# A change to a kernel

A Trainium2 kernel in raw Bass. Each change is traced through the code before it is run; then its result is given, and at the end why.

## The inputs

From the reference program:

~~~python
kernel_name = 'mk_sandwich_d1_jaxref_r8_d59c61'
~~~

The reference program's inputs, by name, type and shape:

~~~text
L0_attn_inputs: float32 [2, 1024, 128]
L0_attn_ln1_g: float32 [128]
L0_attn_ln1_b: float32 [128]
L0_attn_Wq: float32 [128, 16, 8]
L0_attn_Wk: float32 [128, 16, 8]
L0_attn_Wv: float32 [128, 16, 8]
L0_attn_Whq: float32 [16, 8, 32]
L0_attn_Whk: float32 [16, 8, 32]
L0_attn_Wo: float32 [16, 8, 128]
L0_attn_ln2_g: float32 [128]
L0_attn_ln2_b: float32 [128]
L0_attn_W1: float32 [128, 512]
L0_attn_b1: float32 [512]
L0_attn_W2: float32 [512, 128]
L0_attn_b2: float32 [128]
L0_ffn_ln1_w: float32 [4, 128]
L0_ffn_ln2_w: float32 [4, 128]
L0_ffn_wq: float32 [4, 128, 1024]
L0_ffn_wk: float32 [4, 128, 256]
L0_ffn_wv: float32 [4, 128, 256]
L0_ffn_wo: float32 [4, 1024, 128]
L0_ffn_wr: float32 [4, 128, 8]
L0_ffn_wg: float32 [4, 8, 128, 256]
L0_ffn_wu: float32 [4, 8, 128, 256]
L0_ffn_wd: float32 [4, 8, 256, 128]
~~~

## The kernel

This version passes the check below. Parts that the changes do not touch are left out, as marked.

~~~python
from contextlib import ExitStack
import numpy as np
import concourse.bass as bass
from concourse import mybir
F32 = mybir.dt.float32
F32R = mybir.dt.float32r
BF16 = mybir.dt.bfloat16
ALU = mybir.AluOpType
ACT = mybir.ActivationFunctionType
AX = mybir.AxisListType
P = 128
B, SEQ, D = 2, 1024, 128
TPB = SEQ // P
NT = B * TPB
H1, F1, NB, MLP = 16, 8, 32, 512
HG = 4
NG1 = H1 // HG
MCH = MLP // P
CLUSTER = 0.1
L, NH, NKV, HD, FF, E = 4, 16, 4, 64, 256, 8
GQ = NH // NKV
WE = 2 * FF + 2 * D
TRI = [t * (t + 1) // 2 for t in range(TPB + 1)]
NEG = -1.0e9
CH = 512
NCH = SEQ // CH
TPC = TPB // NCH
HEADS = NKV * B
WG = GQ * HD + 2 * HD
def max_pieces(t):
    keys = (t + 1) * P
    return [(h, k0, min(k0 + CH, keys)) for h in range(GQ) for k0 in range(0, keys, CH)]
PIECES = [sum(len(max_pieces(i)) for i in range(t)) for t in range(TPB + 1)]
N_MAX2 = PIECES[TPB]
N_MAXED = N_MAX2 + 1
N_RING = 4
def ring_order():
    order = [("P", 0, c, u) for c in range(NCH) for u in range(3)]
    for n in range(HEADS):
        for c in range(NCH):
            order += [("M", n, t, m) for t in range(c * TPC, (c + 1) * TPC) for m in range(len(max_pieces(t)))]
            order += [("J", n, c)]
            if n + 1 < HEADS:
                order += [("P", n + 1, c, u) for u in range(3)]
    return order
RING = ring_order()
SLOT = {item: i for i, item in enumerate(RING)}
assert len(RING) % N_RING == 0
STEPS = [(t, kt) for t in range(TPB) for kt in range(t + 1)]
def planned(plan, priority, handover, late=0, narrow="", switch=0):
    missing = {key: len(set(after)) for key, (_, after) in plan.items()}
    users = {}
    for key, (_, after) in plan.items():
        for a in set(after):
            users.setdefault(a, []).append(key)
    end, free, ready, order = {}, {}, {}, {engine: [] for engine in ("tensor", "scalar", "vector", "gpsimd", "sync", "land")}
    def seen(a, engine):
        if a[0] == engine or "land" in (a[0], engine):
            return end[a]
        return end[a] + handover + late * (a[0] == "tensor")
    def arrive(key):
        ready[key] = max([0] + [seen(a, key[0]) for a in plan[key][1]])
    def start(key):
        if key[0] == "land":
            return ready[key]
        before = order["tensor"][-1][0] if order["tensor"] else "S"
        turn = key[0] == "tensor" and narrow and (key[1][0] in narrow) != (before in narrow)
        return max(ready[key], free.get(key[0], 0) + switch * bool(turn))
    for key in plan:
        if not missing[key]:
# ... lines 71 to 84 left out
    def stage(engine, name, cost, *after):
        plan[engine, name] = (cost, [a for a in after if a])
# ... lines 87 to 116 left out
CLUSTER_PREPARE = cluster_order(False, True)
CLUSTER_BOTH = cluster_order(True, True)
CLUSTER_ATTEND = cluster_order(True, False)
def attention_order():
    plan = {}
    def stage(engine, name, cost, *after):
        plan[engine, name] = (cost, [a for a in after if a])
    def step(g):
        return (g // TRI[TPB], *STEPS[g % TRI[TPB]])
    for g in range(HEADS * TRI[TPB]):
        n, t, kt = step(g)
        T = n * TPB + t
        def back(engine, what, k):
            return (engine, (what, *step(g - k))) if g >= k else None
        def tile(engine, what, k):
            return (engine, (what, *divmod(T - k, TPB))) if T >= k else None
# ... lines 133 to 146 left out
    for j in range(NT // 2):
        stage("tensor", ("W", j), 1300, ("scalar", ("W", j - 4)) if j >= 4 else None, ("tensor", ("W", j - 1)) if j else None,
              ("tensor", ("P", 0, j // 4, 2)))
        stage("scalar", ("W", j), 600, ("tensor", ("W", j)))
    last = {}
    def then(engine, name, cost, *after):
        kind = engine, name[0]
        stage(engine, name, cost, last.get(kind), *after)
        last[kind] = engine, name
    for i, item in enumerate(RING):
        what, n, *part = item
        free = RING[i - N_RING] if i >= N_RING else None
        turn = [("tensor", RING[i - 1]) if i else None, free and ("scalar" if free[0] == "J" else "vector", free)]
        if what == "P":
            c, u = part
            older = (n, c - 1) if c else (n - 1, NCH - 1) if n else None
            stage("tensor", item, 675, *turn)
            then("vector", item, 1400, ("tensor", item), older and (("gpsimd", ("L", *older, u)) if u < 2 else ("vector", ("K", *older))))
            then("gpsimd", ("A", n, c, u), 1320, ("land", ("R", n, c)))
            attended = ("tensor", ("S", n - B, *((TPC - 1, TPC - 1) if u < 2 and c == 0 else (TPB - 1, TPB - 1)))) if n >= B else None
            then("scalar", ("H", n, c, u), 640 * (1 + (u == 2)), ("gpsimd", ("A", n, c, u)), older and ("land", ("Q", *older)), attended)
            if u < 2:
                then("gpsimd", ("L", n, c, u), 1320, ("scalar", ("H", n, c, u)), older and ("land", ("Q", *older)))
                continue
            then("vector", ("K", n, c), 700, ("scalar", ("H", n, c, u)))
            stage("sync", ("R", n, c), 2500, ("vector", item), older and ("gpsimd", ("A", *older, 2)))
            stage("land", ("R", n, c), 3400, ("sync", ("R", n, c)))
            stage("sync", ("Q", n, c, 0), 3400, ("scalar", ("H", n, c, 1)))
            stage("sync", ("Q", n, c, 1), 2300, ("gpsimd", ("L", n, c, 1)), ("sync", ("Q", n, c, 0)))
            stage("land", ("Q", n, c), 4000, ("sync", ("Q", n, c, 1)))
        elif what == "M":
            t, m = part
            _, k0, k1 = max_pieces(t)[m]
            stage("tensor", item, max(200, (k1 - k0) / 2.3) + 100 * (k1 == (t + 1) * P), ("land", ("Q", n, t // TPC)),
                  ("vector", ("K", n, t // TPC)), *turn)
            then("vector", item, 80 + 1.04 * (k1 - k0), ("tensor", item), ("tensor", ("J", n - 1, t // TPC)) if n else None)
        else:
            c = part[0]
            if c:
                then("vector", ("X", n), 150, last["vector", "M"])
            stage("tensor", item, 200, ("vector", ("X", n)) if c else last["vector", "M"], *turn)
            then("scalar", item, 280, ("tensor", item), ("land", ("J", n - 1, c)) if n else None)
            stage("sync", item, 560, ("scalar", item), ("sync", ("J", *((n, 0) if c else (n - 1, 1)))) if n or c else None)
            stage("land", item, 1800, ("sync", item))
    return planned(plan, "WKHRQJAXLDOVSPM", 150, 150, "VD", 110)
LAYER = attention_order()
def ds(i, n=1):
    return bass.ds(i, n)
class Norm:
    def __init__(self, sem, name, kind, eps, src, out, turned=None):
        self.square = None
        self.kind, self.eps, self.src, self.out, self.turned = kind, eps, src, out, turned
        self.vec, self.act, self.ten = sem(name + "_vec"), sem(name + "_act"), sem(name + "_ten")
        self.centred = 6 if kind == "ln" else 0
        self.var_ready = self.centred + 5
        self.out_ready = self.centred + 10
        self.steps_vec = self.out_ready + (0 if turned is None else (8 if turned == "split" else 4))
        self.steps_act = 5 + (4 if turned == "split" else 0)
        self.steps_ten = 4 if turned else 0
    def full(self, c):
        return self.out_ready + ([1, 2, 4, 6][c] if self.turned == "split" else c + 1)
def program(nc, x_in, ln1_g, ln1_b, Wq, Wk, Wv, Whq, Whk, Wo, ln2_g, ln2_b, W1, b1, W2, b2,
            f_ln1, f_ln2, wq, wk, wv, wo, wr, wg, wu, wd, cos_in, sin_in, out):
    with ExitStack() as ctx:
        def sem(name):
            return ctx.enter_context(nc.semaphore(name))
        def sb(name, shape, dt=F32, where=ctx):
            return where.enter_context(nc.sbuf_tensor(name, shape, dt))
        psA = ctx.enter_context(nc.psum_tensor("psA", [P, 6, 512], F32))
        psS, psM = psA[:, 0:4, :], psA[:, 4:6, :]
        psO = [ctx.enter_context(nc.psum_tensor(f"psO{i}", [P, 512], F32)) for i in range(2)]
        psG, psC, acc = psA[:, 0:3, :], psA[:, 3, :], [psO[0][:, :], psO[1][:, :], psA[:, 4, :], psA[:, 5, :]]
        psS1, psM1 = psA[:, 0:3, :], psA[:, 3:6, :]
        ring = [psA[:, i, :] for i in range(2, 6)]
# ... lines 221 to 231 left out
        identb = sb("identb", [P, P], BF16)
# ... lines 233 to 293 left out
        maskq = sb("maskq", [P, P], BF16, where=second)
# ... lines 295 to 297 left out
        ks = [sb(f"ks_{b}", [P, 2, SEQ], F32R, where=second) for b in range(B)]
        vv = [outer[:, :, :].rearrange("p t d -> p (t d)").rearrange("p (t n) -> p t n", t=TPB),
              sb("vv_1", [P, TPB, NKV * HD], where=second)]
        mxp = sb("mxp", [P, 2, GQ * TPC], where=second)
        mxq = sb("mxq", [P, NCH, GQ * TPC], where=second)
        mrow2 = [sb(f"mrow2_{c}", [GQ * TPC, P], F32R, where=second) for c in range(NCH)]
# ... lines 304 to 328 left out
        qs1 = [sb(f"qs1_{b}", [P, NCH, GQ, CH], F32R, where=attn_only) for b in range(B)]
# ... lines 330 to 350 left out
        kept = nc.dram_tensor("outer_kept", (P, NT * D), F32, kind="Internal").ap()
# ... lines 352 to 358 left out
        s_smn = sem("cluster_normed")
        s_v32c, s_v32 = sem("v32_constants"), sem("v32_filled")
        s_tmc, s_tmh, s_tml = sem("stack1_constants"), sem("stack1_high"), sem("stack1_low")
        s_tt1, s_st, s_stv = sem("stacks1_turned"), sem("q_stack1_stored"), sem("k_stack1_stored")
        s_mm1, s_mr1, s_mt1, s_mc1 = sem("max1_scores"), sem("max1_taken"), sem("max1_turned"), sem("max1_copied")
        s_row, s_w2 = sem("max1_in_stack"), sem("mlp_weights_loaded")
        s_qk1, s_ex1, s_pv1 = sem("scores1"), sem("exp1"), sem("pv1")
        s_oc1, s_ot1, s_on1 = sem("out1_copied"), sem("out1_turned"), sem("out1_normed")
        s_a1t, s_a1s, s_wo1, s_wo1x = sem("attn1_turned"), sem("attn1_stored"), sem("wo1_in_psum"), sem("wo1_added")
        s_up1, s_re1, s_dn1, s_dx1 = sem("up1_in_psum"), sem("relu1"), sem("down1_in_psum"), sem("down1_added")
        s_r1, s_r2 = sem("outer1_updated"), sem("outer2_updated")
        s_cs2, s_cs1, s_c2l = sem("constants2_made"), sem("constants1_zeroed"), sem("constants2_loaded")
        s_aw, s_ew = sem("attention_weights_loaded"), sem("expert_weights_loaded")
        s_wsh, s_wsl = sem("attention_weights_high"), sem("attention_weights_low")
        s_ksp, s_tb, s_tbs = sem("outer_kept"), sem("tables_turned"), sem("tables_stored")
        s_vp, s_vs = sem("values_in_psum"), sem("values_stored")
        s_pj, s_rp, s_rot = sem("qk2_in_psum"), sem("rope_products"), sem("rope_halves_swapped")
        s_ad, s_hi, s_lo, s_kl, s_dup = sem("roped"), sem("stack2_high"), sem("q_stack2_low"), sem("k_stack2_low"), sem("stacks2_stored")
        s_ms, s_mr, s_jt, s_mc, s_rw = (sem("max2_scores"), sem("max2_taken"), sem("max2_turned"), sem("max2_copied"),
                                        sem("max2_in_stack"))
        s_qk, s_ex, s_su, s_pv = sem("scores2"), sem("exp2"), sem("probabilities_summed"), sem("pv2")
        s_dn, s_rd, s_at, s_wo, s_wx = (sem("denominator_in_psum"), sem("denominator_inverted"),
                                        sem("attention_normed"), sem("wo2_in_psum"), sem("wo2_added"))
        s_cl1, s_cl2 = sem("clipped_after_attention"), sem("clipped_after_experts")
        s_rl, s_rv, s_re = sem("router_logits_in_psum"), sem("router_steps"), sem("router_exp")
        s_eh, s_el = sem("expert_weights_high"), sem("expert_weights_low")
        s_gu, s_si, s_hf, s_hh, s_hl = (sem("gate_up_in_psum"), sem("silu"), sem("hidden_full"),
                                        sem("hidden_high"), sem("hidden_low"))
        s_cb, s_hc, s_se = sem("routing_weights_in_psum"), sem("hidden_weighted"), sem("expert_selected")
        s_cz = sem("routing_rows_zeroed")
        s_ct, s_cth, s_ctl = sem("routing_weights_turned"), sem("routing_weights_high"), sem("routing_weights_low")
        s_yd, s_yc, s_yt, s_yx = sem("down2_in_psum"), sem("experts_copied"), sem("experts_turned"), sem("experts_added")
        N_ROUTE = 19
        N_UNIT = 8
        AHEAD = 3
        PV_FREE = 2 * TPB + 2
        N_CS2 = 10 + E + 5
        def norm_vector(v, n, run=0, gain=None, bias=None, start=()):
            for s, value in start:
                v.wait_ge(s, value)
            base, k = run * n.steps_vec, 0
            abase, tbase = run * n.steps_act, run * n.steps_ten
            def done(ins):
                nonlocal k
                k += 1
                ins.then_inc(n.vec, 1)
            def own():
                v.wait_ge(n.vec, base + k)
            x = n.src
            if n.kind == "ln":
                done(nc.vector.tensor_reduce(tot[:, :], n.src[:, :, :], AX.X, ALU.add))
                own()
                done(nc.vector.tensor_scalar(mean[:, :], tot[:, :], 1.0 / D, None, ALU.mult))
                own()
                for c in range(4):
# ... lines 414 to 425 left out
            for c in range(4):
                ts = slice(4 * c, 4 * c + 4)
                done(nc.vector.tensor_tensor(n.out[:, ts, :], x[:, ts, :], rstd[:, ts].unsqueeze(2).broadcast_to([P, 4, D]), ALU.mult))
            def whole(c, dst):
                v.wait_ge(n.ten, tbase + c + 1)
                if bias is None:
                    done(nc.vector.tensor_scalar(dst, psM[:, c % 2, :], gain, None, ALU.mult))
                else:
                    done(nc.vector.tensor_scalar(dst, psM[:, c % 2, :], gain, bias, ALU.mult, ALU.add))
            def low(c):
                v.wait_ge(n.act, abase + 6 + c)
                done(nc.vector.tensor_tensor(xl[:, c * 512:(c + 1) * 512], xw[:, c % 2, :],
                                             xh[:, c * 512:(c + 1) * 512], ALU.subtract))
# ... lines 439 to 466 left out
        def norm_tensor(t, n, run=0):
            vbase = run * n.steps_vec
            for c in range(4):
                t.wait_ge(n.vec, vbase + n.out_ready - 3 + c)
                if c >= 2:
                    t.wait_ge(n.vec, vbase + n.full(c - 2))
                for i in range(4):
                    ins = nc.tensor.transpose(psM[:, c % 2, i * P:(i + 1) * P], normed[:, 4 * c + i, :], ident[:, :])
                ins.then_inc(n.ten, 1)
        block = ctx.enter_context(nc.Block())
        @block.sync
        def _(sp):
# ... lines 479 to 491 left out
            for m in range(MCH):
                sp.dma_start(b1c[:, m:m + 1], b1[m * P:(m + 1) * P].rearrange("(p a) -> p a", a=1)).then_inc(s_w1, 16)
            sp.dma_start(b2r[:, :], b2.rearrange("(a d) -> a d", a=1).broadcast_to([P, D])).then_inc(s_w1, 16)
            with sp.Fori(0, NG1) as g:
                for b in range(B):
# ... lines 497 to 509 left out
            def expert_weights(l, e):
                sp.wait_ge(s_el, l * E + e + 1)
                sp.dma_start(est[:, 0:FF], wg[ds(l), ds(e), :, :].rearrange("a e d n -> (a e d) n")).then_inc(s_ew, 16)
                sp.dma_start(est[:, FF:2 * FF], wu[ds(l), ds(e), :, :].rearrange("a e d n -> (a e d) n")).then_inc(s_ew, 16)
                for f in range(2):
                    sp.dma_start(est[:, 2 * FF + f * D:2 * FF + (f + 1) * D],
                                 wd[ds(l), ds(e), f * P:(f + 1) * P, :].rearrange("a e p d -> (a e p) d")).then_inc(s_ew, 16)
            with sp.Fori(0, L) as l:
                sp.wait_ge(s_cl1, l + 1)
                sp.dma_start(wst[:, :, 0:GQ * HD], wq[ds(l), :, :].rearrange("a d (g n) -> (a d) g n", g=NKV)).then_inc(s_aw, 16)
                for j in range(2):
                    k0 = (GQ + j) * HD
                    sp.dma_start(wst[:, :, k0:k0 + HD], wk[ds(l), :, :].rearrange("a d (g n) -> (a d) g n", g=NKV)).then_inc(s_aw, 16)
                sp.dma_start(wvst[:, :], wv[ds(l), :, :].rearrange("a d n -> (a d) n")).then_inc(s_aw, 16)
                for g in range(NKV):
# ... lines 525 to 531 left out
                for what, n, c, *part in LAYER["sync"]:
                    b, u = n % B, (l * HEADS + n) * NCH + c
                    if what == "R":
                        sp.wait_ge(s_rp, 6 * u + 6)
                        for k in range(4):
                            to, of = k * 32, (k ^ 1) * 32
                            sp.dma_start(rbp[to:to + 32, :, :], rb[of:of + 32, :, :]).then_inc(s_rot, 16)
                    elif what == "Q" and part[0] == 0:
                        sp.wait_ge(s_hi, 4 * u + 2)
                        for e in range(2):
                            for r in range(2):
                                sp.dma_start(qs1[b][r * HD:(r + 1) * HD, c, e:GQ:2, :].bitcast(F32),
                                             qt[e * HD:(e + 1) * HD, :, :].bitcast(F32)).then_inc(s_dup, 16)
                    elif what == "Q":
                        sp.wait_ge(s_lo, 2 * u + 2)
                        for e in range(2):
                            sp.dma_start(qs2[b][HD:P, c, e:GQ:2, :].bitcast(F32),
                                         qlt[e * HD:(e + 1) * HD, :, :].bitcast(F32)).then_inc(s_dup, 16)
                    elif what == "J":
                        sp.wait_ge(s_mc, u + 1)
                        sp.dma_start(qs2[b][0:1, c, :, :].bitcast(F32).rearrange("a h (t n) -> a (h t) n", t=TPC),
                                     mrow2[c][:, :].bitcast(F32)).then_inc(s_rw, 16)
                with sp.Fori(2, E) as e:
                    expert_weights(l, e)
            sp.wait_ge(s_cl1, L + 1)
            sp.dma_start(outer[:, :, :].rearrange("p t d -> p (t d)"), kept).then_inc(s_x, 16)
            sp.wait_ge(s_r2, 1)
            sp.dma_start(out.rearrange("b (t p) d -> p (b t) d", p=P), outer[:, :, :]).then_inc(s_out, 16)
            sp.wait_ge(s_out, 16)
        N_GAIN = 16 * (4 + 3)
        N_W1 = 16 * (2 * L + 2 + MCH + 2 * H1)
        N_AW = 16 * (5 + 4 * NKV)
        @block.gpsimd
        def _(g_):
            g = nc.gpsimd
            g_.sem_inc(s_su, 4)
            g_.sem_inc(s_hl, 4)
            g.memset(bd[:, :, :], 0.0).then_inc(s_const, 1)
            g.memset(ident[:, :], 0.0).then_inc(s_cs1, 1)
            g_.wait_ge(s_cs1, 1)
# ... lines 572 to 581 left out
            for u in range(2 * NT):
                dst = (qb, kb)[u // NT][:, u % NT, :].rearrange("p (h n) -> p h n", h=H1)
                g_.wait_ge(s_smb, 2 * u + 2)
                g.tensor_tensor(dst, dst, smr[:, u % 2, :].unsqueeze(2).broadcast_to([P, H1, NB]), ALU.mult).then_inc(s_smn, 1)
            g_.wait_ge(s_v32c, 2)
            g_.wait_ge(s_qkv_sb, NT)
# ... lines 588 to 594 left out
            g_.wait_ge(s_r1, 1)
            g.memset(maskq[:, :], 0.0).then_inc(s_cs2, 1)
            g.memset(maskk[:, :], 0.0).then_inc(s_cs2, 1)
            g.memset(ones64[:, :], 1.0).then_inc(s_cs2, 1)
            g.memset(identb[:, :], 0.0).then_inc(s_cs2, 1)
            for b in range(B):
                g.memset(qs2[b][0:HD, :, :, :].bitcast(F32), 0.0).then_inc(s_cs2, 1)
                g.memset(ks[b][0:HD, 1, :].bitcast(F32), 0.0).then_inc(s_cs2, 1)
            g.memset(zeros[:, :].bitcast(F32), 0.0).then_inc(s_cs2, 1)
            g.tensor_tensor(selcol[:, :], ident[:, 0:E], ident[:, 32:32 + E], ALU.add).then_inc(s_cs2, 1)
# ... lines 605 to 613 left out
            for b in range(B):
                g.memset(ks[b][0:1, 1, :].bitcast(F32), 1.0).then_inc(s_cs2, 1)
            def ready(le, e, ee):
                g_.wait_ge(s_eh, le + 1)
                g.tensor_tensor(el[ee][:, :], est[:, :], eh[ee][:, :], ALU.subtract).then_inc(s_el, 1)
                g.tensor_copy(sel[:, ee, :], selcol[:, ds(e)].broadcast_to([P, P])).then_inc(s_se, 1)
            with g_.Fori(0, L) as l:
                ready(l * E, 0, 0)
# ... lines 622 to 651 left out
                def experts(ep, last):
                    for ee in range(2):
                        e = ep * 2 + ee
                        for i in range(N_UNIT):
                            n = (l * E + e) * N_UNIT + i
                            g_.wait_ge(s_hh, n + 5)
                            g.tensor_tensor(hidl[:, i % 4, :], hid[:, i % 4, :], hidh[:, i % 4, :], ALU.subtract).then_inc(s_hl, 1)
                            if i == 4 and not (last and ee == 1):
                                ready(l * E + e + 1, e + 1, 1 - ee)
# ... lines 661 to 664 left out
        def _(a):
# ... lines 666 to 678 left out
            for u in range(2 * NT):
                dst = (qb, kb)[u // NT][:, u % NT, :]
                a.wait_ge(s_sma, 2 * u + 2)
                act(dst, dst, ACT.Exp).then_inc(s_sme, 1)
            a.wait_ge(s_tmc, 2)
            a.wait_ge(s_smn, 2 * NT)
            def heads(order, g, b, g_next, b_next):
                it, it_next = g * B + b, g_next * B + b_next
                for what, *i in order["scalar"]:
                    if what == "H":
# ... lines 689 to 695 left out
                        act(tmq[:, t % 2, :, 0:64].rearrange("p h (r n) -> p h r n", r=2),
                            qh.unsqueeze(2).broadcast_to([P, HG, 2, NB]), ACT.Copy, scale=CLUSTER).then_inc(s_tmh, 1)
                        act(tmq[:, t % 2, :, 104:120].rearrange("p h (r n) -> p h r n", r=2),
                            qq.unsqueeze(2).broadcast_to([P, HG, 2, F1]), ACT.Copy, scale=float(F1) ** -0.5).then_inc(s_tmh, 1)
                        act(tmk[:, t % 2, :, :].rearrange("p h (r n) -> p h r n", r=2)[:, :, :, 0:NB],
                            kh.unsqueeze(2).broadcast_to([P, HG, 2, NB]), ACT.Copy).then_inc(s_tmh, 1)
                        act(tmk[:, t % 2, :, 96:128].rearrange("p h (r n) -> p h r n", r=2)[:, :, :, F1:2 * F1],
                            kk.unsqueeze(2).broadcast_to([P, HG, 2, F1]), ACT.Copy).then_inc(s_tmh, 1)
                    elif what == "E":
                        t = i[0]
# ... lines 706 to 737 left out
            def split_high(le, ee):
                a.wait_ge(s_ew, 64 * le + 64)
                a.wait_ge(s_yd, N_UNIT * le + 4)
                act(eh[ee][:, :], est[:, :], ACT.Copy).then_inc(s_eh, 1)
            with a.Fori(0, L) as l:
# ... lines 743 to 748 left out
                for what, n, *i in LAYER["scalar"]:
                    if what == "W":
                        j = n
                        a.wait_ge(s_vp, NT // 2 * l + j + 1)
                        if j == 0:
                            a.wait_ge(s_ksp, 16)
                        act(vv[j // 4][:, 2 * (j % 4):2 * (j % 4) + 2, :].rearrange("p t n -> p (t n)"), spare[j % 4], ACT.Copy).then_inc(s_vs, 1)
                        continue
                    it, b = l * HEADS + n, n % B
                    if what == "S":
                        k = TRI[i[0]] + i[1]
                        n_ex = it * TRI[TPB] + k
                        a.wait_ge(s_qk, n_ex + 1)
                        a.wait_ge(s_pv, n_ex + 1)
                        a.wait_ge(s_su, n_ex + 1)
                        act(prob[:, k % 4, :], psS[:, k % 2, :], ACT.Exp, scale=float(HD) ** -0.5).then_inc(s_ex, 1)
                    elif what == "J":
                        u, c = it * NCH + i[0], i[0]
                        a.wait_ge(s_jt, u + 1)
                        if n:
                            a.wait_ge(s_rw, 16 * (u - 1))
                        act(mrow2[c][:, :], ring[SLOT["J", n, c] % N_RING][0:GQ * TPC, 0:P], ACT.Copy, scale=-1.0).then_inc(s_mc, 1)
                    elif what == "H":
                        c, w = i
                        u, cs = it * NCH + c, slice(c * CH, (c + 1) * CH)
                        if n >= B and w:
                            a.wait_ge(s_qk, (it - B) * TRI[TPB] + (TRI[TPC] if w == 1 and c == 0 else TRI[TPB]))
                        a.wait_ge(s_ad, 3 * u + w + 1)
                        if w < 2:
                            if n or c:
                                a.wait_ge(s_dup, 96 * u)
                            act(qt[:, w, :], ra[:, w, :], ACT.Copy).then_inc(s_hi, 1)
                        else:
                            act(ks[b][0:HD, 0, cs], ra[0:HD, 2, :], ACT.Copy).then_inc(s_hi, 1)
                            act(ks[b][HD:P, 1, cs], ra[HD:P, 2, :], ACT.Copy).then_inc(s_hi, 1)
                norm_scalar(a, n6, l, start=((s_cl1, l + 2),))
                a.wait_ge(s_rv, N_ROUTE * l + 3)
                act(rt[0][:, :, :], rt[0][:, :, :], ACT.Exp).then_inc(s_re, 1)
                def silu(n, i):
                    a.wait_ge(s_gu, n + 1)
                    a.wait_ge(s_hf, n + 1)
                    act(gate[:, i % 2, :], psG[:, 2 * i % 3, :], ACT.Silu).then_inc(s_si, 1)
                def experts(ep, last):
                    n0 = (l * (E // 2) + ep) * 2 * N_UNIT
                    for i in range(2 * N_UNIT):
                        if not (last and i == 2 * N_UNIT - 1):
                            silu(n0 + i + 1, (i + 1) % (2 * N_UNIT))
                        a.wait_ge(s_hc, n0 + i + 2)
                        a.wait_ge(s_yd, n0 + i + 9)
                        act(hidh[:, i % 4, :], hid[:, i % 4, :], ACT.Copy).then_inc(s_hh, 1)
                        if i % N_UNIT == 3 and not (last and i > N_UNIT):
                            le = (l * (E // 2) + ep) * 2 + i // N_UNIT
                            split_high(le + 1, 1 - i // N_UNIT)
# ... lines 802 to 814 left out
        def _(t_):
# ... lines 816 to 845 left out
            def heads(order, g, b, g_next, b_next):
                it, it_next = g * B + b, g_next * B + b_next
                for what, *i in order["tensor"]:
# ... lines 849 to 878 left out
                    elif what == "S":
                        n = i[0]
                        c, kt, h = n // (TPB * HG), n // HG % TPB, n % HG
                        if n == 0:
                            t_.wait_ge(s_row, 16 * it + 16)
                        t_.wait_ge(s_ex1, it * N_S1 + max(n + 1, 3))
                        mm(psS1[:, n % 3, :], kst[b][:, h, kt * P:(kt + 1) * P], qst[b][:, h, c * 512:(c + 1) * 512],
                           start=True, stop=True).then_inc(s_qk1, 1)
# ... lines 887 to 918 left out
            for c in range(4):
                t_.wait_ge(s_a1s, c + 1)
                for i in range(4):
                    T = 4 * c + i
# ... lines 923 to 925 left out
            def up1(c):
                t_.wait_ge(n2.vec, n2.full(c))
                for m in range(MCH):
                    n = c * MCH + m
                    if n >= 4:
                        t_.wait_ge(s_re1, n - 3)
                    mm(psS[:, n % 4, :], w_up[:, m * P:(m + 1) * P], xT[:, c * 512:(c + 1) * 512],
                       start=True, stop=True).then_inc(s_up1, 1)
# ... lines 934 to 954 left out
            with t_.Fori(0, L) as l:
                norm_tensor(t_, n5, l)
                def vacant(item):
                    if SLOT[item] < N_RING:
                        return
                    what, n, *part = RING[SLOT[item] - N_RING]
                    it = l * HEADS + n
                    if what == "P":
                        t_.wait_ge(s_rp, 2 * (3 * (it * NCH + part[0]) + part[1] + 1))
                    elif what == "M":
                        t_.wait_ge(s_mr, it * N_MAXED + PIECES[part[0]] + part[1] + 1)
                    else:
                        t_.wait_ge(s_mc, it * NCH + part[0] + 1)
                def bank_of(item):
                    return ring[SLOT[item] % N_RING]
                def project(n, c, w):
                    g, b = n // B, n % B
                    xs = slice(b * SEQ + c * CH, b * SEQ + (c + 1) * CH)
                    ws = slice(w * P, (w + 1) * P)
                    vacant(("P", n, c, w))
                    dst = bank_of(("P", n, c, w))
                    mm(dst, wah[:, g, ws], xh[:, xs], start=True, stop=False)
                    mm(dst, wal[:, g, ws], xh[:, xs], start=False, stop=False)
                    mm(dst, wah[:, g, ws], xl[:, xs], start=False, stop=True).then_inc(s_pj, 1)
                def project_values(j):
                    if j >= 4:
                        t_.wait_ge(s_vs, NT // 2 * l + j - 3)
                    for k in range(2):
                        ts = slice((2 * j + k) * P, (2 * j + k + 1) * P)
                        dst = spare[j % 4][:, k * NKV * HD:(k + 1) * NKV * HD]
                        mm(dst, xh[:, ts], wvh[:, :], start=True, stop=False)
                        mm(dst, xh[:, ts], wvl[:, :], start=False, stop=False)
                        ins = mm(dst, xl[:, ts], wvh[:, :], start=False, stop=True)
                    ins.then_inc(s_vp, 1)
                def maximum(it, n, t, m):
                    c, b = t // TPC, n % B
                    if m == 0 and t % TPC == 0:
                        u = it * NCH + c
                        t_.wait_ge(s_dup, 96 * (u + 1))
                        t_.wait_ge(s_hi, 4 * u + 4)
                        t_.wait_ge(s_kl, u + 1)
                    vacant(("M", n, t, m))
                    bank = bank_of(("M", n, t, m))
                    h, k0, k1 = max_pieces(t)[m]
                    diagonal = k1 == (t + 1) * P
                    ins = mm(bank[:, 0:k1 - k0], qs1[b][:, c, h, t % TPC * P:(t % TPC + 1) * P], ks[b][:, 0, k0:k1],
                             start=True, stop=not diagonal)
                    if diagonal:
                        ins = mm(bank[:, k1 - k0 - P:k1 - k0], identb[:, :], maskq[:, :], start=False, stop=True)
                    ins.then_inc(s_ms, 1)
                def turn_maximum(it, n, c):
                    t_.wait_ge(s_mr, it * N_MAXED + (PIECES[TPC], N_MAXED)[c])
                    vacant(("J", n, c))
                    nc.tensor.transpose(bank_of(("J", n, c))[0:GQ * TPC, 0:P], mxq[:, c, :], ident[:, :]).then_inc(s_jt, 1)
                def scores2(it, t, kt, b):
                    i = TRI[t] + kt
                    c, qs = t // TPC, slice(t % TPC * P, (t % TPC + 1) * P)
                    if kt == 0:
                        t_.wait_ge(s_rw, 16 * (it * NCH + c + 1))
                    t_.wait_ge(s_ex, it * TRI[TPB] + i + 3)
                    tile = slice(kt * P, (kt + 1) * P)
                    mm(psS[:, i % 2, :], ks[b][:, 0, tile], qs1[b][:, c, :, qs], start=True, stop=False)
                    ins = mm(psS[:, i % 2, :], ks[b][:, 1, tile], qs2[b][:, c, :, qs], start=False, stop=(kt < t))
                    if kt == t:
                        ins = mm(psS[:, i % 2, :], identb[:, :], maskk[:, :].unsqueeze(1).broadcast_to([P, GQ, P]), start=False, stop=True)
                    ins.then_inc(s_qk, 1)
                def values(it, t, kt, g, b):
                    i = TRI[t] + kt
                    t_.wait_ge(s_ex, it * TRI[TPB] + i + 5)
                    if kt == 0:
                        t_.wait_ge(s_wx, it * TPB + t + 1)
                    for q in range(2):
                        ins = mm(psO[t % 2][q * HD:(q + 1) * HD, 0:256], vv[b][:, kt, g * HD:(g + 1) * HD], prob[:, i % 4, q * 256:(q + 1) * 256],
                                 start=(kt == 0), stop=(kt == t))
                    ins.then_inc(s_pv, 1)
                def denominator(it, t):
                    total = prob[:, 0, :] if t == 0 else psum_k[:, t % 2, :]
                    if t != 0:
                        t_.wait_ge(s_su, it * TRI[TPB] + (TRI[t] + t if t > 0 else -1) + 5)
                    else:
                        t_.wait_ge(s_ex, it * TRI[TPB] + 5)
                        t_.wait_ge(s_wx, it * TPB + 1)
                    for q in range(2):
                        ins = mm(psO[t % 2][q * HD:(q + 1) * HD, 256:512], ones64[:, :], total[:, q * 256:(q + 1) * 256],
                                 start=True, stop=True)
                    ins.then_inc(s_dn, 1)
                def out_projection(it, t, g):
                    t_.wait_ge(s_at, it * TPB + t + 2)
                    for i in range(2):
                        ins = mm(psO[t % 2][:, 0:D], att[:, t % 2, i * P:(i + 1) * P],
                                 wos[:, g, i, :], start=(i == 0), stop=(i == 1))
                    ins.then_inc(s_wo, 1)
# ... lines 1047 to 1077 left out
                def up2(ep, i):
# ... lines 1079 to 1092 left out
                    expand(psG[:, (2 * i + 1) % 3, :], ee, FF + f * P, cs).then_inc(s_gu, 1)
                def expand(dst, ee, w0, cs):
                    mm(dst, eh[ee][:, w0:w0 + P], xh[:, cs], start=True, stop=False)
                    mm(dst, eh[ee][:, w0:w0 + P], xl[:, cs], start=False, stop=False)
                    return mm(dst, el[ee][:, w0:w0 + P], xh[:, cs], start=False, stop=True)
                def weights(ep, i):
                    pair, i = l * (E // 2) + ep + i // (2 * N_UNIT), i % (2 * N_UNIT)
                    ee, c = i // N_UNIT, i // 2 % 4
                    if c == 0:
                        t_.wait_ge(s_se, pair * 2 + ee + 1)
                    t_.wait_ge(s_hc, pair * 2 * N_UNIT + i + 1)
                    mm(psC, sel[:, ee, :], combT[:, c * 512:(c + 1) * 512], start=True, stop=True).then_inc(s_cb, 1)
                def down2(ep, i):
                    n, ee, c, f = (l * (E // 2) + ep) * 2 * N_UNIT + i, i // N_UNIT, i // 2 % 4, i % 2
                    w0 = 2 * FF + f * D
                    t_.wait_ge(s_hl, n + 5)
                    mm(acc[c], eh[ee][:, w0:w0 + D], hidh[:, i % 4, :], start=False, stop=False, skip_group_check=True)
                    mm(acc[c], el[ee][:, w0:w0 + D], hidh[:, i % 4, :], start=False, stop=False, skip_group_check=True)
                    mm(acc[c], eh[ee][:, w0:w0 + D], hidl[:, i % 4, :], start=False, stop=True, skip_group_check=True).then_inc(s_yd, 1)
                def experts(ep, last):
                    for i in range(2 * N_UNIT):
                        more = i + AHEAD < (2 * N_UNIT if last else 3 * N_UNIT)
                        if more:
                            up2(ep, i + AHEAD)
                        down2(ep, i)
                        if more and (i + AHEAD) % 2 == 0:
                            weights(ep, i + AHEAD)
# ... lines 1120 to 1141 left out
        def _(v):
# ... lines 1143 to 1160 left out
            def off(u):
                dst = (qb, kb)[u // NT][:, u % NT, :].rearrange("p (h n) -> p h n", h=H1)
                lg = psO[u % 2][:, :].rearrange("p (h n) -> p h n", h=H1)
                v.wait_ge(s_lg, u + 1)
                vec.tensor_reduce(smm[:, u % 2, :], lg, AX.X, ALU.max).then_inc(s_sma, 1)
                v.wait_ge(s_sma, 2 * u + 1)
                vec.tensor_tensor(dst, lg, smm[:, u % 2, :].unsqueeze(2).broadcast_to([P, H1, NB]), ALU.subtract).then_inc(s_sma, 1)
            off(0)
            for u in range(2 * NT):
# ... lines 1170 to 1172 left out
                v.wait_ge(s_sme, u + 1)
                vec.tensor_reduce(sms[:, u % 2, :], dst, AX.X, ALU.add).then_inc(s_smb, 1)
                if u >= 2:
                    v.wait_ge(s_smn, u - 1)
# ... lines 1177 to 1179 left out
            def heads(order, g, b, g_next, b_next):
                it, it_next = g * B + b, g_next * B + b_next
                for what, *i in order["vector"]:
# ... lines 1183 to 1202 left out
                    elif what == "M":
# ... lines 1204 to 1206 left out
                        v.wait_ge(s_mm1, it_next * N_MAX1 + m + 1)
                        vec.tensor_reduce(mxp1[:, m // 2, m % 2:m % 2 + 1], psM1[:, (m + 1) % 3, :], AX.X, ALU.max).then_inc(s_mr1, 1)
                    elif what == "J":
                        v.wait_ge(s_mr1, it_next * (N_MAX1 + 1) + N_MAX1 + 1)
                        vec.tensor_tensor(mxq1[:, :], mxp1[:, :, 0], mxp1[:, :, 1], ALU.max).then_inc(s_mr1, 1)
                    elif what == "C":
                        c = i[0]
                        v.wait_ge(s_pv1, it * 2 * TPB + (c + 1) * TPB + PV_FREE)
                        vec.tensor_copy(osb[:, c, :], psO[c][:, :]).then_inc(s_oc1, 1)
                    elif what == "D":
# ... lines 1217 to 1223 left out
                        vec.tensor_tensor(attn1[:, b * TPB + 4 * c:b * TPB + 4 * c + 4, ds(g * (HG * F1), HG * F1)]
                                          .rearrange("p t (h f) -> p t h f", h=HG), tok[:, :, :, 0:F1],
                                          rd1[:, :, :].unsqueeze(3).broadcast_to([P, 4, HG, F1]), ALU.mult).then_inc(s_on1, 1)
            heads(CLUSTER_PREPARE, 0, 0, 0, 0)
            with v.Fori(0, NG1 - 1) as g:
# ... lines 1229 to 1244 left out
            v.wait_ge(s_dx1, 4)
            vec.tensor_tensor(inner[:, :, :], inner[:, :, :], b2r[:, :].unsqueeze(1).broadcast_to([P, NT, D]), ALU.add).then_inc(s_dx1, 1)
            norm_vector(v, n3, start=((s_dx1, 5),))
            v.wait_ge(n3.vec, n3.steps_vec)
# ... lines 1249 to 1252 left out
            with v.Fori(0, L) as l:
# ... lines 1254 to 1259 left out
                def normalise(it, t):
                    v.wait_ge(s_dn, it * TPB + t + 3)
                    if t == 0:
                        v.wait_ge(s_pv, it * TRI[TPB] + 5)
                    v.wait_ge(s_at, it * TPB + t + 1)
                    vec.reciprocal(rden[:, :], psO[t % 2][:, 256:512]).then_inc(s_rd, 1)
                    v.wait_ge(s_rd, it * TPB + t + 1)
                    vec.tensor_tensor(att[:, t % 2, :], psO[t % 2][:, 0:256], rden[:, :], ALU.mult).then_inc(s_at, 1)
                for what, n, *i in LAYER["vector"]:
# ... lines 1269 to 1271 left out
                    elif what == "O":
# ... lines 1273 to 1275 left out
                        T = b * TPB + t
                        vec.tensor_tensor(inner[:, T, :], inner[:, T, :], psO[t % 2][:, 0:D], ALU.add).then_inc(s_wx, 1)
                    elif what == "P":
                        c, w = i
                        u, cs = it * NCH + c, slice(c * CH, (c + 1) * CH)
                        v.wait_ge(s_pj, 3 * u + w + 1)
                        if n or c:
                            if w < 2:
                                v.wait_ge(s_lo, 2 * (u - 1) + w + 1)
                            else:
                                v.wait_ge(s_kl, u)
                        bank = ring[SLOT["P", n, c, w] % N_RING]
                        vec.tensor_tensor(rb[:, w, :], bank, sinT[:, cs], ALU.mult).then_inc(s_rp, 1)
                        vec.tensor_tensor(ra[:, w, :], bank, cosT[:, cs], ALU.mult).then_inc(s_rp, 1)
                    elif what == "K":
                        c = i[0]
                        u, cs = it * NCH + c, slice(c * CH, (c + 1) * CH)
                        v.wait_ge(s_hi, 4 * u + 4)
                        vec.tensor_tensor(ks[b][HD:P, 0, cs], ra[HD:P, 2, :], ks[b][HD:P, 1, cs], ALU.subtract).then_inc(s_kl, 1)
                    elif what == "M":
                        t, m = i
                        c, (h, k0, k1) = t // TPC, max_pieces(t)[m]
                        if m == 0 and t % TPC == 0:
                            if n:
                                v.wait_ge(s_jt, (it - 1) * NCH + c + 1)
                            if c:
                                v.wait_ge(s_mr, it * N_MAXED + PIECES[TPC])
                        v.wait_ge(s_ms, it * N_MAX2 + PIECES[t] + m + 1)
                        col = h * TPC + t % TPC
                        dst = mxp[:, k0 // CH, col:col + 1] if c else mxq[:, 0, col:col + 1]
                        vec.tensor_reduce(dst, ring[SLOT["M", n, t, m] % N_RING][:, 0:k1 - k0], AX.X, ALU.max).then_inc(s_mr, 1)
                    elif what == "X":
                        v.wait_ge(s_mr, it * N_MAXED + N_MAX2)
                        vec.tensor_tensor(mxq[:, 1, :], mxp[:, 0, :], mxp[:, 1, :], ALU.max).then_inc(s_mr, 1)
                v.wait_ge(s_wx, (l * NKV * B + NKV * B) * TPB + 2)
                vec.tensor_scalar(inner[:, :, :], inner[:, :, :], 100.0, -100.0, ALU.min, ALU.max).then_inc(s_cl1, 1)
                norm_vector(v, n6, l, fcol[:, ds(l + L)])
                k = 0
                def route(ins):
                    nonlocal k
                    k += 1
                    ins.then_inc(s_rv, 1)
                    if k < N_ROUTE:
                        v.wait_ge(s_rv, N_ROUTE * l + k)
                def over(x):
                    return x[:, :].unsqueeze(2).broadcast_to([P, NT, E])
                v.wait_ge(s_rl, l + 1)
                lg = rt[4][:, :, :]
                first_of = order[:, :].unsqueeze(1).broadcast_to([P, NT, E])
                route(vec.tensor_reduce(lg, psO[0][:, 0:NT * 2 * E].rearrange("p (t a e) -> p t e a", t=NT, a=2), AX.X, ALU.add))
                route(vec.tensor_reduce(r1[0][:, :], lg, AX.X, ALU.max))
                route(vec.tensor_tensor(rt[0][:, :, :], lg, over(r1[0]), ALU.subtract))
                v.wait_ge(s_re, l + 1)
                route(vec.tensor_reduce(r1[0][:, :], rt[0][:, :, :], AX.X, ALU.max))
                route(vec.tensor_tensor(rt[1][:, :, :], rt[0][:, :, :], over(r1[0]), ALU.is_equal))
                route(vec.tensor_tensor(rt[2][:, :, :], rt[1][:, :, :], first_of, ALU.mult))
                route(vec.tensor_reduce(r1[1][:, :], rt[2][:, :, :], AX.X, ALU.max))
                route(vec.tensor_tensor(rt[1][:, :, :], rt[2][:, :, :], over(r1[1]), ALU.is_equal))
                route(vec.scalar_tensor_tensor(out=rt[3][:, :, :], in0=rt[1][:, :, :], scalar=-2.0, in1=rt[0][:, :, :],
                                               op0=ALU.mult, op1=ALU.add))
                route(vec.tensor_reduce(r1[2][:, :], rt[3][:, :, :], AX.X, ALU.max))
                route(vec.tensor_tensor(rt[4][:, :, :], rt[3][:, :, :], over(r1[2]), ALU.is_equal))
                route(vec.tensor_tensor(rt[2][:, :, :], rt[4][:, :, :], first_of, ALU.mult))
                route(vec.tensor_reduce(r1[1][:, :], rt[2][:, :, :], AX.X, ALU.max))
                route(vec.tensor_tensor(rt[4][:, :, :], rt[2][:, :, :], over(r1[1]), ALU.is_equal))
                route(vec.tensor_tensor(rt[5][:, :, :], rt[1][:, :, :], rt[4][:, :, :], ALU.add))
# ... lines 1342 to 1350 left out
                def experts(ep):
                    for i in range(2 * N_UNIT):
                        n = (l * (E // 2) + ep) * 2 * N_UNIT + i
                        v.wait_ge(s_si, n + 3)
                        v.wait_ge(s_hh, n + 1)
                        v.wait_ge(s_hl, n + 1)
                        vec.tensor_tensor(hid[:, i % 4, :], gate[:, i % 2, :], psG[:, (2 * i + 1) % 3, :], ALU.mult).then_inc(s_hf, 1)
                        v.wait_ge(s_hf, n + 3)
                        v.wait_ge(s_cb, (l * (E // 2) + ep) * N_UNIT + i // 2 + 1)
                        vec.tensor_tensor(hid[:, i % 4, :], hid[:, i % 4, :], psC, ALU.mult).then_inc(s_hc, 1)
# ... lines 1361 to 1366 left out
                v.wait_ge(s_yx, 4 * l + 4)
                vec.tensor_scalar(inner[:, :, :], inner[:, :, :], 100.0, -100.0, ALU.min, ALU.max).then_inc(s_cl2, 1)
            norm_vector(v, n7, start=((s_cl2, L + 1),))
            v.wait_ge(n7.vec, n7.steps_vec)
            v.wait_ge(s_x, 48)
            vec.tensor_tensor(outer[:, :, :], outer[:, :, :], normed[:, :, :], ALU.add).then_inc(s_r2, 1)
_INS = ["L0_attn_inputs", "L0_attn_ln1_g", "L0_attn_ln1_b", "L0_attn_Wq", "L0_attn_Wk", "L0_attn_Wv", "L0_attn_Whq",
# ... lines 1374 to 1376 left out
def rope_tables():
    inv = (1.0 / np.float32(10000.0) ** (np.arange(0, HD, 2, dtype=np.float32) / np.float32(HD))).astype(np.float32)
    f = np.arange(SEQ, dtype=np.float32)[:, None] * inv
    c, s = np.cos(f).astype(np.float32), np.sin(f).astype(np.float32)
    return np.concatenate([c, c], 1), np.concatenate([-s, s], 1)
def kernel(**inputs):
# ... lines 1383 to 1387 left out
    for name, a in [(n, inputs[n]) for n in _INS] + [("rope_cos", cos), ("rope_sin", sin)]:
        a = np.ascontiguousarray(a)
        arrays[f"in_{name}"] = a
        args.append(nc.dram_tensor(f"in_{name}", a.shape, mybir.dt.from_np(a.dtype), kind="ExternalInput").ap())
    args.append(nc.dram_tensor("out_0", (B, SEQ, D), F32, kind="ExternalOutput").ap())
# ... lines 1393 to 1396 left out
~~~

## The check

Each version is built for the chip and then run in the instruction-level simulator with its race detector on. The run must end, and the outputs must be finite and agree with the reference within bounds. A version can fail by a data race, a semaphore race, a deadlock, NaN or inf, wrong values, a read of memory that it has not written, or a refusal by the build. The simulator fills memory that was never written with NaN and refuses most reads of bytes that still belong to an earlier tile. The race detector takes semaphore waits and drains, with what follows from them, as order. Queue order serves between TensorE's matmuls and transposes, except in the row-tile case below; on another engine it does not order a compute instruction's write after an earlier compute instruction's read, whatever the distance. It also counts as data races, when nothing orders them, two engines on one PSUM bank and 32-partition quadrant, reads included; two matmuls from different row tiles of one tiling mode into one bank and quadrant; and two Pool instructions in which different Q7 cores both read or both write the same 16 partitions, the cores being counted from each operand's start partition. A wait on an engine's compute instruction covers its earlier compute instructions. Most reads of SBUF or PSUM bytes last written under another tensor's name are refused, padding included.

## Change 1, to the kernel above

~~~diff
--- before.py
+++ after.py
@@ -29,7 +29,8 @@
 WG = GQ * HD + 2 * HD
 def max_pieces(t):
     keys = (t + 1) * P
-    return [(h, k0, min(k0 + CH, keys)) for h in range(GQ) for k0 in range(0, keys, CH)]
+    return [(h, w, k0, min(k0 + CH, keys)) for k0 in range(0, keys, CH) for w in (max(1, CH // (keys - k0)),)
+            for h in range(0, GQ, w)]
 PIECES = [sum(len(max_pieces(i)) for i in range(t)) for t in range(TPB + 1)]
 N_MAX2 = PIECES[TPB]
 N_MAXED = N_MAX2 + 1
@@ -176,10 +177,10 @@
             stage("land", ("Q", n, c), 4000, ("sync", ("Q", n, c, 1)))
         elif what == "M":
             t, m = part
-            _, k0, k1 = max_pieces(t)[m]
-            stage("tensor", item, max(200, (k1 - k0) / 2.3) + 100 * (k1 == (t + 1) * P), ("land", ("Q", n, t // TPC)),
+            _, w, k0, k1 = max_pieces(t)[m]
+            stage("tensor", item, w * max(115, (k1 - k0) / 2.2) + (90 + w * 35) * (k1 == (t + 1) * P), ("land", ("Q", n, t // TPC)),
                   ("vector", ("K", n, t // TPC)), *turn)
-            then("vector", item, 80 + 1.04 * (k1 - k0), ("tensor", item), ("tensor", ("J", n - 1, t // TPC)) if n else None)
+            then("vector", item, 150 + 1.04 * w * (k1 - k0), ("tensor", item), ("tensor", ("J", n - 1, t // TPC)) if n else None)
         else:
             c = part[0]
             if c:
@@ -374,8 +375,8 @@
         s_vp, s_vs = sem("values_in_psum"), sem("values_stored")
         s_pj, s_rp, s_rot = sem("qk2_in_psum"), sem("rope_products"), sem("rope_halves_swapped")
         s_ad, s_hi, s_lo, s_kl, s_dup = sem("roped"), sem("stack2_high"), sem("q_stack2_low"), sem("k_stack2_low"), sem("stacks2_stored")
-        s_ms, s_mr, s_jt, s_mc, s_rw = (sem("max2_scores"), sem("max2_taken"), sem("max2_turned"), sem("max2_copied"),
-                                        sem("max2_in_stack"))
+        s_ms, s_mr, s_jt, s_mc = (sem("max2_scores"), sem("max2_taken"), sem("max2_turned"), sem("max2_copied"))
+        s_rw = [sem(f"max2_in_stack_{c}") for c in range(NCH)]
         s_qk, s_ex, s_su, s_pv = sem("scores2"), sem("exp2"), sem("probabilities_summed"), sem("pv2")
         s_dn, s_rd, s_at, s_wo, s_wx = (sem("denominator_in_psum"), sem("denominator_inverted"),
                                         sem("attention_normed"), sem("wo2_in_psum"), sem("wo2_added"))
@@ -550,7 +551,7 @@
                     elif what == "J":
                         sp.wait_ge(s_mc, u + 1)
                         sp.dma_start(qs2[b][0:1, c, :, :].bitcast(F32).rearrange("a h (t n) -> a (h t) n", t=TPC),
-                                     mrow2[c][:, :].bitcast(F32)).then_inc(s_rw, 16)
+                                     mrow2[c][:, :].bitcast(F32)).then_inc(s_rw[c], 16)
                 with sp.Fori(2, E) as e:
                     expert_weights(l, e)
             sp.wait_ge(s_cl1, L + 1)
@@ -766,7 +767,7 @@
                         u, c = it * NCH + i[0], i[0]
                         a.wait_ge(s_jt, u + 1)
                         if n:
-                            a.wait_ge(s_rw, 16 * (u - 1))
+                            a.wait_ge(s_rw[c], 16 * it)
                         act(mrow2[c][:, :], ring[SLOT["J", n, c] % N_RING][0:GQ * TPC, 0:P], ACT.Copy, scale=-1.0).then_inc(s_mc, 1)
                     elif what == "H":
                         c, w = i
@@ -995,12 +996,15 @@
                         t_.wait_ge(s_kl, u + 1)
                     vacant(("M", n, t, m))
                     bank = bank_of(("M", n, t, m))
-                    h, k0, k1 = max_pieces(t)[m]
+                    h, w, k0, k1 = max_pieces(t)[m]
+                    bank = bank[:, 0:w * (k1 - k0)].rearrange("p (h n) -> p h n", h=w)
                     diagonal = k1 == (t + 1) * P
-                    ins = mm(bank[:, 0:k1 - k0], qs1[b][:, c, h, t % TPC * P:(t % TPC + 1) * P], ks[b][:, 0, k0:k1],
-                             start=True, stop=not diagonal)
+                    for i in range(w):
+                        ins = mm(bank[:, i, :], qs1[b][:, c, h + i, t % TPC * P:(t % TPC + 1) * P], ks[b][:, 0, k0:k1],
+                                 start=(i == 0), stop=not diagonal)
                     if diagonal:
-                        ins = mm(bank[:, k1 - k0 - P:k1 - k0], identb[:, :], maskq[:, :], start=False, stop=True)
+                        ins = mm(bank[:, :, k1 - k0 - P:k1 - k0], identb[:, :], maskq[:, :].unsqueeze(1).broadcast_to([P, w, P]),
+                                 start=False, stop=True)
                     ins.then_inc(s_ms, 1)
                 def turn_maximum(it, n, c):
                     t_.wait_ge(s_mr, it * N_MAXED + (PIECES[TPC], N_MAXED)[c])
@@ -1010,7 +1014,7 @@
                     i = TRI[t] + kt
                     c, qs = t // TPC, slice(t % TPC * P, (t % TPC + 1) * P)
                     if kt == 0:
-                        t_.wait_ge(s_rw, 16 * (it * NCH + c + 1))
+                        t_.wait_ge(s_rw[c], 16 * (it + 1))
                     t_.wait_ge(s_ex, it * TRI[TPB] + i + 3)
                     tile = slice(kt * P, (kt + 1) * P)
                     mm(psS[:, i % 2, :], ks[b][:, 0, tile], qs1[b][:, c, :, qs], start=True, stop=False)
@@ -1294,16 +1298,16 @@
                         vec.tensor_tensor(ks[b][HD:P, 0, cs], ra[HD:P, 2, :], ks[b][HD:P, 1, cs], ALU.subtract).then_inc(s_kl, 1)
                     elif what == "M":
                         t, m = i
-                        c, (h, k0, k1) = t // TPC, max_pieces(t)[m]
+                        c, (h, w, k0, k1) = t // TPC, max_pieces(t)[m]
                         if m == 0 and t % TPC == 0:
                             if n:
                                 v.wait_ge(s_jt, (it - 1) * NCH + c + 1)
                             if c:
                                 v.wait_ge(s_mr, it * N_MAXED + PIECES[TPC])
                         v.wait_ge(s_ms, it * N_MAX2 + PIECES[t] + m + 1)
-                        col = h * TPC + t % TPC
-                        dst = mxp[:, k0 // CH, col:col + 1] if c else mxq[:, 0, col:col + 1]
-                        vec.tensor_reduce(dst, ring[SLOT["M", n, t, m] % N_RING][:, 0:k1 - k0], AX.X, ALU.max).then_inc(s_mr, 1)
+                        dst = (mxp[:, k0 // CH, :] if c else mxq[:, 0, :]).rearrange("p (h t) -> p h t", t=TPC)[:, h:h + w, t % TPC]
+                        bank = ring[SLOT["M", n, t, m] % N_RING][:, 0:w * (k1 - k0)].rearrange("p (h n) -> p h n", h=w)
+                        vec.tensor_reduce(dst, bank, AX.X, ALU.max).then_inc(s_mr, 1)
                     elif what == "X":
                         v.wait_ge(s_mr, it * N_MAXED + N_MAX2)
                         vec.tensor_tensor(mxq[:, 1, :], mxp[:, 0, :], mxp[:, 1, :], ALU.max).then_inc(s_mr, 1)
~~~

### Trace

1. The diff, in order.
 - `max_pieces`: tuples become `(h, w, k0, k1)`, with k0 outermost; this alters PIECES, N_MAX2, N_MAXED, RING and SLOT.
 - `attention_order`: costs of "M" on tensor and vector.
 - Semaphores: `s_rw` becomes a list of NCH = 2.
 - Sync "J": increments `s_rw[c]`. Scalar "J": waits `s_rw[c] >= 16 * it`.
 - `maximum`: up to w heads in one ring bank (psA banks 2..5), and one mask matmul over all w.
 - `scores2`: waits `s_rw[c] >= 16 * (it + 1)`.
 - Vector "M": one reduce of `[P, w, n]` into w columns of mxp or mxq.

2. Piece counts. t=0: keys 128, w = 4, 1 piece. t=1: keys 256, w = 2, 2 pieces. t=2: 384, w = 1, 4 pieces. t=3: 4 pieces. t=4: k0=0 gives 512//640 = 0, so w = 1 and 4 pieces; k0=512 leaves 128, so w = 4 and 1 piece; 5 in all. t=5: 4 + 2 = 6. t=6 and t=7: 8 each. PIECES = 0, 1, 3, 7, 11, 16, 22, 30, 38; N_MAX2 = 38, N_MAXED = 39. The largest piece is w * n = 512 fp32, one 2 KiB bank. The range step w divides GQ = 4 in each case, so `h + w` never exceeds 4.

3. Ring length: "P" 8*2*3 = 48, "M" 8*38 = 304, "J" 16, total 368 = 4*92. `assert len(RING) % N_RING == 0` holds, and each layer starts again at slot 0, bank 2.

4. Do counting waits still name the right piece? `s_ms` gets one increment per piece from the last matmul; vector waits `it * N_MAX2 + PIECES[t] + m + 1`. For it=1, t=4, m=4 that is 38+11+5 = 54, and the tensor's 54th increment is that piece. `s_mr` gets 38 reduces plus one "X" = 39 per head. `vacant` waits `it * N_MAXED + PIECES + m + 1`, and "X" comes after the head's last "M", so the count is exact. `turn_maximum` waits 11 for c=0 and 39 for c=1, which cover every reduce that writes `mxq[:, 0]` and the "X". These close.

5. Are two accesses to a ring bank ordered? The plan keeps tensor ring items in RING order through `("tensor", RING[i - 1])`, and each one passes `vacant`, naming the item four slots earlier. With "J" as that item it waits `s_mc`, the scalar reader's count. The group mask matmul carries the only `s_ms` increment. Matmuls complete in program order by the Trainium skill's TensorE page, so the earlier ones of the piece are covered. The reader is vector alone. No cross-engine bank overlap results. At the layer end, the last "J" is read by scalar before `s_mc`, its DMA follows, and `scores2` waits `s_rw`, so the expert banks come later.

6. Does the second head's matmul add to stale data? For t=0: matmul i=0 writes columns 0..127 with `start=(i == 0)`; i=1,2,3 write 128..255, 256..383, 384..511 with start False. The skill's PSUM page says a `first_mm` clears the bits of the whole 2 KiB bank over the written quadrants, and a matmul without it overwrites where the bit is clear. All 128 partitions are written, so the clear reaches every quadrant; columns are disjoint, so each later head overwrites. Starting each head anew would have cleared earlier bits before the mask add; this code avoids that. Previous contents, even NaN, are not read.

7. Then the mask: `stop=not diagonal`. w > 1 occurs only when keys - k0 is 128 or 256, and there k1 = keys, so diagonal is true and the mask matmul always closes the group. For t=1, w=2: output `bank[:, :, 128:256]`, columns 128..255 and 384..511, bits set by the two head matmuls, so it adds. The moving operand `maskq...broadcast_to([P, w, P])` has shape [P, 2, 128], matching; for t=0 both are [P, 4, 128], 512 columns. For w=1 the shapes are [P, 1, 128]. A broadcast moving operand of this kind already appears in `scores2` with maskk; the instruction itself admits steps per dimension. Operands are in SBUF and the output in PSUM. A group check could dislike start False on columns that no start named: `skip_group_check=True` in `down2` shows such a check exists. Its granularity is not printed. There every matmul printed has start False, including those after a stop; here a group is open in the bank throughout. This remains the residual risk, not a shown fault.

8. Reduce. Input `[P, w, n]` over X gives `[P, w]`; dst is `rearrange("p (h t) -> p h t")[:, h:h + w, t % TPC]`, shape [P, w], step 4 elements. Element h sits at column h*4 + t%4, the old `col`. For t=5, k0=512, m=4: h 0..1 go to mxp[:, 1, 1] and [.., 5]; m=5 gives columns 9 and 13. Over t=4..7 both halves of mxp receive all 16 columns before "X"; t=0..3 fill all 16 of mxq[:, 0]. Nothing unwritten is read. One PSUM input, fp32 output in SBUF: legal for VectorE.

9. Overwrites of mxp and mxq: head n, c=0 waits `s_jt >= (it-1)*2 + 1`, the transpose reading mxq[:, 0]. At c=1 it waits `s_mr >= it*39 + 11`, beyond `it*39`, which includes the previous "X" reading mxp; and `s_jt >= (it-1)*2 + 2` covers mxq[:, 1]. Closed.

10. `s_rw[c]`. One DMA per head per c, 16 each. Before "J" of head it, exactly `it` DMAs targeted `s_rw[c]`, so `16 * it` is their full total; mrow2[c] is free. For n=0 of a later layer there is no wait, but head 7's `scores2` waited on the full total, and the chain through `s_wx`, `s_cl1` and the next layer precedes. `scores2` at it=0 waits 16, at it=9 waits 160, the tenth DMA. Can a later DMA's increments help meet a wait? DMA it+1 requires scalar's wait on 16*(it+1), so no two are in flight on one semaphore. The old shared semaphore let c=0 and c=1 overlap; the split separates them. The tuple now unpacks four names from four calls. Every printed use of `s_rw` is indexed; uses in omitted lines cannot be judged.

11. Deadlock: `planned` receives the same dependency kinds with fewer "M" items. Each "M" still depends on landed Q, on K, on the ring predecessor and on J of the previous head. The new `s_rw` waits ask for nothing outside the J chain modelled there. Parts of `planned` and `attention_order` are left out, but costs only alter priority among ready work. Operand buffers are guarded too: "H" with w = 1 waits `s_qk` for head it-2 before Q refills qs1, and w = 2 waits for all its scores before ks is rewritten; those scores followed the maxima through `s_rw`.

12. Weighing: the riskiest new access is the start-False matmul on fresh columns of a bank; `start=(i == 0)` with the whole-bank clear and disjoint columns closes it. Counts, columns, ring slots and DMA totals all agree. No printed line yields a fault; the small remainder lies with the unseen group check. The forecast is a pass.

Verdict before the run: it passes the check (chance of passing: 88 in 100).

### Result

The version passed the check. It also gave the right result on a Trainium2 chip.

## Why change 1 passed

A near version failed with a semaphore race:

~~~text
SemaphoreRace: PE (I-22018) waits for semaphore $192 max2_in_stack >= 240, which can be met by SP (I-752) (incremented it to 240) and also by SP (I-756) (incremented it to 256): on hardware the wait may pass after either.
~~~

From that version to this one:

~~~diff
--- before.py
+++ after.py
@@ -376,6 +376,6 @@
         s_pj, s_rp, s_rot = sem("qk2_in_psum"), sem("rope_products"), sem("rope_halves_swapped")
         s_ad, s_hi, s_lo, s_kl, s_dup = sem("roped"), sem("stack2_high"), sem("q_stack2_low"), sem("k_stack2_low"), sem("stacks2_stored")
-        s_ms, s_mr, s_jt, s_mc, s_rw = (sem("max2_scores"), sem("max2_taken"), sem("max2_turned"), sem("max2_copied"),
-                                        sem("max2_in_stack"))
+        s_ms, s_mr, s_jt, s_mc = (sem("max2_scores"), sem("max2_taken"), sem("max2_turned"), sem("max2_copied"))
+        s_rw = [sem(f"max2_in_stack_{c}") for c in range(NCH)]
         s_qk, s_ex, s_su, s_pv = sem("scores2"), sem("exp2"), sem("probabilities_summed"), sem("pv2")
         s_dn, s_rd, s_at, s_wo, s_wx = (sem("denominator_in_psum"), sem("denominator_inverted"),
@@ -552,5 +552,5 @@
                         sp.wait_ge(s_mc, u + 1)
                         sp.dma_start(qs2[b][0:1, c, :, :].bitcast(F32).rearrange("a h (t n) -> a (h t) n", t=TPC),
-                                     mrow2[c][:, :].bitcast(F32)).then_inc(s_rw, 16)
+                                     mrow2[c][:, :].bitcast(F32)).then_inc(s_rw[c], 16)
                 with sp.Fori(2, E) as e:
                     expert_weights(l, e)
@@ -768,5 +768,5 @@
                         a.wait_ge(s_jt, u + 1)
                         if n:
-                            a.wait_ge(s_rw, 16 * (u - 1))
+                            a.wait_ge(s_rw[c], 16 * it)
                         act(mrow2[c][:, :], ring[SLOT["J", n, c] % N_RING][0:GQ * TPC, 0:P], ACT.Copy, scale=-1.0).then_inc(s_mc, 1)
                     elif what == "H":
@@ -1015,5 +1015,5 @@
                     c, qs = t // TPC, slice(t % TPC * P, (t % TPC + 1) * P)
                     if kt == 0:
-                        t_.wait_ge(s_rw, 16 * (it * NCH + c + 1))
+                        t_.wait_ge(s_rw[c], 16 * (it + 1))
                     t_.wait_ge(s_ex, it * TRI[TPB] + i + 3)
                     tile = slice(kt * P, (kt + 1) * P)
~~~

The easiest place to break is the count that tells TensorE the c=0 row has landed in `qs2`. In the near version both chunks' "J" DMAs incremented one `s_rw`, and `scores2` waited `16 * (it * NCH + c + 1)`. The message's 240 is 16 * 15, which gives it = 7, c = 0; the increment to 256 is it = 7, c = 1. With both DMAs in flight, engine completions of the second can fill the count before the first has all landed. That is the Trainium skill's DMA page's warning about two DMAs sharing a semaphore, and the message agrees with it.

Here c=0 and c=1 count apart. `a.wait_ge(s_rw[c], 16 * it)` makes scalar see all earlier increments of that chunk before it writes `mrow2[c]`. The next DMA waits on `s_mc` after that, so it cannot stand in for an earlier one. At n = 0 of a later layer, head 7's `scores2` waits and the chain through `s_wx` and `s_cl1` do this.

The original kernel also shared `s_rw` and passed. Likely its planned order put head 7's c=0 score wait before the c=1 "J", and the fewer maxima, with their new planned costs, moved that "J" earlier. `planned` is partly left out, so this ordering is not shown.

The trace in hindsight. The forecast was right. Step 10 decided it: it says "The old shared semaphore let c=0 and c=1 overlap; the split separates them", and its counts hold (16 at it=0, 160 at it=9). The totals recount: 38 pieces per head, 39 with "X", and 368 ring items, which is 4 * 92.

Step 12 ranked the start-False matmuls as the riskiest access, while the near version's failure lay in step 10's semaphore. The result settles step 7's doubt about the group check for this kernel: the run in the simulator ended without a refusal. Step 11 rested partly on left-out lines of `planned` and `attention_order`, and step 10 set aside any unprinted use of `s_rw`; the pass settles both for this version.

To carry over. When a change to piece counts or costs reorders a planned schedule, check each semaphore shared by several DMAs: an intermediate count is sound only if the next DMA on it is ordered after that wait, or after full completion of the earlier ones.
